# A change to a kernel

A Trainium2 kernel in raw Bass. Each change is traced through the code before it is run; then its result is given, and at the end why.

## The inputs

The reference program's inputs, by name, type and shape:

~~~text
x: float32 [2500, 256]
src: int32 [82500]
dst: int32 [82500]
edge_attr_256: float32 [82500, 256]
L0_gnn_We1: float32 [256, 512]
L0_gnn_be1: float32 [512]
L0_gnn_We2: float32 [512, 256]
L0_gnn_be2: float32 [256]
L0_gnn_Wn1: float32 [256, 512]
L0_gnn_bn1: float32 [512]
L0_gnn_Wn2: float32 [512, 256]
L0_gnn_bn2: float32 [256]
L0_gnn_eps: float32 [1]
~~~

## The kernel

This version passes the check below. Parts that the changes do not touch are left out, as marked.

~~~python
from contextlib import ExitStack
import concourse.bass as bass
from concourse import mybir
ALU = mybir.AluOpType
ACT = mybir.ActivationFunctionType
AX = mybir.AxisListType
F32 = mybir.dt.float32
F32R = mybir.dt.float32r
I32 = mybir.dt.int32
P = 128
NODES = 2500
EDGES = 82500
F = 256
HID = 512
EB = 512
J = EB // P
Q = 32
S = EB // Q
KF = F // P
KH = HID // P
BLOCKS = -(-EDGES // EB)
OVERLAP = BLOCKS * EB - EDGES
WIN = -(-NODES // P)
TAILN = NODES - (WIN - 1) * P
GROUPS = WIN // J
POOL_GROUPS = 3
LOOP = (BLOCKS - 4) // 2
LN_EPS = 1e-5
FAR = 8192
def gnn_program(nc, x, src, dst, edge, We1, be1, We2, be2, Wn1, bn1, Wn2, bn2, eps, out):
    assert WIN % J == 0 and BLOCKS % 2 == 0 and BLOCKS > P and EB == 4 * P
    ctx = ExitStack()
    with ctx:
        def sb(name, shape, dt=F32):
            return ctx.enter_context(nc.sbuf_tensor(name, shape, dt))
        def bank(name, shape):
            return ctx.enter_context(nc.psum_tensor(name, shape, F32))
        def sem(name):
            return ctx.enter_context(nc.semaphore(name))
        htab = nc.dram_tensor("h_rows", (WIN * P, F), F32, kind="Internal").ap()
        wtab = nc.dram_tensor("windows", (2 * P, 4), I32, kind="Internal").ap()
        ltab = nc.dram_tensor("smallest", (2 * P,), I32, kind="Internal").ap()
        h_sb = sb("h_sb", [P, WIN, F])
        acc = sb("acc", [P, WIN, F])
        w1 = {k: [sb(f"w1{k}_{p}", [P, KF, HID], F32R) for p in ("hi", "lo")] for k in ("e", "n")}
        w2 = {k: [sb(f"w2{k}_{p}", [P, KH, F], F32R) for p in ("hi", "lo")] for k in ("e", "n")}
        b1 = {k: sb(f"b1{k}", [P, KH]) for k in ("e", "n")}
        b2 = {k: sb(f"b2{k}", [P, F]) for k in ("e", "n")}
        ep1 = sb("ep1", [P, 1])
# ... lines 50 to 53 left out
        hid = sb("hid", [P, 2, EB])
        hid_hi = [sb(f"hid_hi{i}", [P, KH, EB], F32R) for i in range(2)]
        hid_lo = [sb(f"hid_lo{i}", [P, KH, EB], F32R) for i in range(2)]
        hg = [sb(f"hg{i}", [P, J, F]) for i in range(2)]
# ... lines 58 to 63 left out
        part_id = sb("part_id", [P, 1])
        ident = sb("ident", [P, P])
        dst_i = sb("dst_i", [P, 2, EB], I32)
        dst_f = sb("dst_f", [P, 2, EB])
        src_i, src_f = (
            h_sb[:, 4 * n:4 * n + 4, :].rearrange("p t f -> p (t f)").rearrange("p (c e) -> p c e", c=2)
            for n in range(2))
# ... lines 71 to 81 left out
        dst_col = sb("dst_col", [P, BLOCKS, J])
        mod_col = sb("mod_col", [P, BLOCKS, J])
        src_col = sb("src_col", [P, BLOCKS, J], I32)
        idx_now = [sb(f"idx_now{i}", [P, J], I32) for i in range(2)]
        stats = sb("stats", [P, WIN, 6])
        mv = sb("mv", [P, WIN, 2])
        var_e = sb("var_e", [P, WIN])
        std0 = sb("std0", [P, WIN])
        std1 = sb("std1", [P, WIN])
        std2 = sb("std2", [P, WIN])
        rstd = sb("rstd", [P, WIN])
        eps_t = sb("eps_t", [P, 1])
        mark = sb("mark", [1, 1])
        psT = [bank(f"psT{k}", [P, EB]) for k in range(KF)]
        psH = [bank(f"psH{i}", [P, EB]) for i in range(3)]
        psM = [bank(f"psM{q}", [P, 2, F]) for q in range(2)]
        psA = bank("psA", [P, EB])
        H_BANK = [0, 1, 2, 0]
        x_in = [sem(f"x_in{g}") for g in range(GROUPS)]
        src_in = sem("src_in")
        dst_in = sem("dst_in")
        w_in = [sem(f"w_in{i}") for i in range(4)]
        small_in = sem("small_in")
        e_loaded = [sem(f"e_loaded{i}") for i in range(2)]
        gathered = [sem(f"gathered{i}") for i in range(2)]
# ... lines 107 to 110 left out
        iota_done = sem("iota_done")
# ... lines 112 to 115 left out
        src_float = sem("src_float")
        dst_float = sem("dst_float")
        src_T = sem("src_T")
        dst_T = sem("dst_T")
        src_cols = sem("src_cols")
        dst_cols = sem("dst_cols")
        win_done = sem("win_done")
        ln_var = sem("ln_var")
        ln_sqrt = sem("ln_sqrt")
        ln_z = sem("ln_z")
        acc_relu = sem("acc_relu")
        acc_init = sem("acc_init")
        h_pool = sem("h_pool")
        h_dve = sem("h_dve")
        eps_done = sem("eps_done")
        whi_done = sem("whi_done")
        wlo_done = sem("wlo_done")
        tr_done = sem("tr_done")
        ehi_done = sem("ehi_done")
        elo_done = sem("elo_done")
        t_done = sem("t_done")
# ... lines 137 to 139 left out
        hfull_done = sem("hfull_done")
        hlo_done = sem("hlo_done")
# ... lines 142 to 154 left out
        xb_done = sem("xb_done")
        block = ctx.enter_context(nc.Block())
        def staged(t, k):
            return t[:, :, :].rearrange("p a b -> p (a b)").rearrange("p (k h) -> p k h", k=k)
        def rows(t):
            return t.rearrange("(t p) f -> p t f", p=P)
        W1_IN, W2_IN, WN1_IN, WN2_IN = w_in
        FULLN = (WIN - 1) * P
        @block.sync
        def _(sp):
            sp.wait_ge(pads_done, 3)
            last = BLOCKS - 1 - P
            sp.dma_start(src_i[:, 0, :], src[0:P * EB].rearrange("(s e) -> s e", e=EB)).then_inc(src_in, 16)
            sp.dma_start(src_i[0:last, 1, :],
                         src[P * EB:(BLOCKS - 1) * EB].rearrange("(s e) -> s e", e=EB)).then_inc(src_in, 16)
            sp.dma_start(src_i[last:last + 1, 1, :],
                         src[EDGES - EB:EDGES].rearrange("(o e) -> o e", o=1)).then_inc(src_in, 16)
            def load(par, start):
                for q in range(P // Q):
                    sp.dma_start(e_in[par][q * Q:(q + 1) * Q, :, :],
                                 edge[bass.ds(start, EB), 2 * Q * q:2 * Q * (q + 1)].rearrange(
                                     "(s g) f -> s g f", g=S)).then_inc(e_loaded[par], 16)
            load(0, 0)
            for g in range(GROUPS):
                full = min((g + 1) * EB, FULLN)
                sp.dma_start(acc[:, g * J:full // P, :], rows(x[g * EB:full, :])).then_inc(x_in[g], 16)
            sp.dma_start(acc[0:TAILN, WIN - 1, :], x[FULLN:NODES, :]).then_inc(x_in[GROUPS - 1], 16)
            load(1, EB)
            sp.dma_start(dst_i[:, 0, :], dst[0:P * EB].rearrange("(s e) -> s e", e=EB)).then_inc(dst_in, 16)
            sp.dma_start(dst_i[0:last, 1, :],
                         dst[P * EB:(BLOCKS - 1) * EB].rearrange("(s e) -> s e", e=EB)).then_inc(dst_in, 16)
            sp.dma_start(dst_i[last:last + 1, 1, OVERLAP:EB],
                         dst[(BLOCKS - 1) * EB:EDGES].rearrange("(o e) -> o e", o=1)).then_inc(dst_in, 16)
            for g in range(GROUPS):
                if g < POOL_GROUPS:
                    sp.wait_ge(h_pool, g + 1)
                else:
                    sp.wait_ge(h_dve, g - POOL_GROUPS + 1)
                sp.dma_start(rows(htab[g * EB:(g + 1) * EB, :]), h_sb[:, g * J:(g + 1) * J, :]
                             ).then_inc(htab_out, 16)
            sp.wait_ge(win_done, 4)
            sp.dma_start(wtab.rearrange("(c p) w -> p c w", p=P), win_t[:, :, :]).then_inc(wtab_out, 16)
            with nc.allow_non_contiguous_dma(reason="256 numbers, once"):
                sp.dma_start(ltab.rearrange("(c p) -> p c", p=P), lo_mod[:, :]).then_inc(wtab_out, 16)
            sp.wait_ge(wtab_out, 32)
            sp.dma_start(win_row[:, :], wtab[0:BLOCKS, :].rearrange("(o b) w -> o (b w)", o=1)
                         ).then_inc(wrow_in, 16)
            sp.dma_start(lo_row[:, :], ltab[0:BLOCKS].rearrange("(o b) -> o b", o=1).to_broadcast([P, BLOCKS])
                         ).then_inc(wrow_in, 16)
            with sp.Fori(0, (BLOCKS - 4) // 2) as i:
                for par in range(2):
                    sp.wait_ge(tr_done, 2 * i + par + 1)
                    load(par, (2 * i + par + 2) * EB)
            sp.wait_ge(tr_done, BLOCKS - 3)
            load(0, (BLOCKS - 2) * EB)
            sp.wait_ge(tr_done, BLOCKS - 2)
            load(1, EDGES - EB)
            def x_again(g):
                if g < 2:
                    sp.wait_ge(pre_done, 2 * (BLOCKS - 2 + g) + 2)
                if (g + 1) * J < WIN:
                    sp.dma_start(hg[g % 2][:, :, :], rows(x[g * EB:(g + 1) * EB, :])).then_inc(x_back[g % 2], 16)
                else:
                    sp.dma_start(hg[g % 2][:, 0:J - 1, :], rows(x[g * EB:FULLN, :])).then_inc(x_back[g % 2], 16)
                    sp.dma_start(hg[g % 2][0:TAILN, J - 1, :], x[FULLN:NODES, :]).then_inc(x_back[g % 2], 16)
            x_again(0)
            x_again(1)
            for g in range(GROUPS):
# ... lines 223 to 230 left out
                if g + 2 < GROUPS:
                    x_again(g + 2)
            sp.wait_ge(out_done[0], 16 * GROUPS)
            sp.wait_ge(out_done[1], 16 * (GROUPS + 1))
        @block.gpsimd
        def _(pool):
            nc.gpsimd.iota(part_id[:, :], [[0, 1]], base=0, channel_multiplier=1,
                           allow_small_or_imprecise_dtypes=True).then_inc(iota_done, 1)
            nc.gpsimd.iota(node_id[:, 0:P], [[1, P]], base=0, channel_multiplier=0,
                           allow_small_or_imprecise_dtypes=True).then_inc(iota_done, 1)
            nc.gpsimd.iota(node_id[:, P:WIN * P], [[1, (WIN - 1) * P]], base=P, channel_multiplier=0,
                           allow_small_or_imprecise_dtypes=True).then_inc(iota_wide, 1)
            def gather(b, rnd, par, wait=True):
                if wait:
                    pool.wait_ge(pre_done, 2 * b - 2)
                nc.gpsimd.tensor_copy(idx_now[par][:, :], src_col[:, bass.ds(b, 1), :].rearrange(
                    "p b j -> p (b j)")).then_inc(idx_copied, 1)
                copied = b + 1 if type(b) is int else pool.snap(b + 1)
                pool.wait_ge(idx_copied, copied)
                pool.sem_inc(idx_ready, 1)
                for j in range(J):
                    pool.indirect_dma_start(
                        out=hg[par][:, j, :], out_offset=None, in_=htab,
                        in_offset=bass.IndirectOffsetOnAxis(ap=idx_now[par][:, j:j + 1], axis=0),
                    ).then_inc(gathered[par], 16)
            pool.wait_ge(small_in, 80)
            for g in range(POOL_GROUPS):
                pool.wait_ge(acc_relu, g + 1)
                nc.gpsimd.tensor_tensor(
                    h_sb[:, g * J:(g + 1) * J, :], acc[:, g * J:(g + 1) * J, :],
                    b2["e"][:, :].rearrange("p (o f) -> p o f", o=1).to_broadcast([P, J, F]),
                    ALU.add).then_inc(h_pool, 1)
            pool.wait_ge(src_cols, 2)
            pool.wait_ge(wlo_done, 2)
            pool.wait_ge(htab_out, 16 * GROUPS)
            gather(0, 0, 0, wait=False)
            gather(1, 0, 1, wait=False)
            with pool.Fori(0, (BLOCKS - 2) // 2) as i:
                for par in range(2):
                    gather(2 * i + 2 + par, i + 1, par)
        @block.tensor
        def _(pe):
            pe.wait_ge(ident_done, 1)
            def index_T(tab, banks, ready, done):
                pe.wait_ge(ready, 1)
                for c in range(2):
                    for j in range(J):
                        last = nc.tensor.transpose(
                            banks[c][:, j * P:(j + 1) * P], tab[:, c, j * P:(j + 1) * P], ident[:, :])
                    last.then_inc(done, 1)
            def T(g):
                for k in range(KF):
                    if g > 0:
                        pe.wait_ge(nlo_done, 2 * g + k - 1)
                    for j in range(J):
                        last = nc.tensor.transpose(psT[k][:, j * P:(j + 1) * P],
                                                   acc[:, g * J + j, k * P:(k + 1) * P], ident[:, :])
                    last.then_inc(t_done, 1)
            def M1(b, par, kind, first=False):
                hi, lo = w1[kind]
                if kind == "e":
                    pe.wait_ge(elo_done, b + 1)
                else:
                    pe.wait_ge(nlo_done, 2 * (b - BLOCKS) + 2)
                for m in range(KH):
                    if m == 3:
                        pe.wait_ge(hfull_done, 4 * b + 1)
                    elif not first:
                        pe.wait_ge(hfull_done, 4 * b if m == 0 else 4 * b - 3 + m)
                    ps = psH[H_BANK[m]][:, :]
                    c = slice(m * P, (m + 1) * P)
                    for k in range(KF):
                        nc.tensor.matmul(ps, hi[:, k, c], eT_hi[par][:, k, :], start=(k == 0), stop=False)
                        nc.tensor.matmul(ps, hi[:, k, c], eT_lo[par][:, k, :], start=False, stop=False)
                        last = nc.tensor.matmul(ps, lo[:, k, c], eT_hi[par][:, k, :],
                                                start=False, stop=(k == KF - 1))
                    last.then_inc(m1_done, 1)
            def M2(b, par, kind, first=False):
                hi, lo = w2[kind]
                pe.wait_ge(hlo_done, 4 * b + 4)
                for j in range(J):
                    if j % 2 == 0 and not first:
                        pe.wait_ge(pre_done, 2 * b - 1 + j // 2)
                    ps = psM[j // 2][:, j % 2, :]
                    c = slice(j * P, (j + 1) * P)
                    for k in range(KH):
                        nc.tensor.matmul(ps, hid_hi[par][:, k, c], hi[:, k, :], start=(k == 0), stop=False)
                        nc.tensor.matmul(ps, hid_hi[par][:, k, c], lo[:, k, :], start=False, stop=False)
                        last = nc.tensor.matmul(ps, hid_lo[par][:, k, c], hi[:, k, :],
                                                start=False, stop=(k == KH - 1))
                    last.then_inc(m2_done, 1)
            extra = pe.alloc_register("pe_further_windows")
            pe.reg_mov(extra, 0)
            def sum_window(par, s):
                for j in range(J):
                    nc.tensor.matmul(psA[:, 0:F], s[:, j, :], msg_hi[par][:, j, :], start=(j == 0), stop=False)
                    last = nc.tensor.matmul(psA[:, 0:F], s[:, j, :], msg_lo[par][:, j, :],
                                            start=False, stop=(j == J - 1))
                return last
            def AGG(b, par, first=False):
                more = pe.value_load(win_row[0:1, bass.ds(4 * b + 1, 1)], min_val=0, max_val=WIN - 1)
                before = pe.snap(extra, min_val=0, max_val=BLOCKS * WIN)
                pe.wait_ge(mlo_done, 2 * b + 2)
                pe.wait_ge(sel_done, b + 1)
                if not first:
                    pe.wait_ge(added, b)
                    pe.wait_ge(addedx, before + 1)
                sum_window(par, sel[par]).then_inc(agg_done, 1)
                return before, more
            def AGGX(b, par, state):
                before, more = state
                with pe.If(more > 0):
                    with pe.Fori(1, more + 1) as w:
                        pe.wait_ge(added, b + 1)
                        pe.wait_ge(selx_done, before + w)
                        pe.wait_ge(addedx, before + w)
                        sum_window(par, sel_x).then_inc(aggx_done, 1)
                pe.reg_add(extra, extra, more)
            index_T(src_f, [psA[:, :], psH[2][:, :]], src_float, src_T)
            pe.wait_ge(src_cols, 2)
            pe.wait_ge(wlo_done, 1)
            M1(0, 0, "e", first=True)
            index_T(dst_f, [psM[q][:, :, :].rearrange("p a b -> p (a b)") for q in range(2)],
                    dst_float, dst_T)
            M1(1, 1, "e")
            pe.wait_ge(wlo_done, 2)
            pe.wait_ge(dst_cols, 2)
            M2(0, 0, "e", first=True)
            pe.wait_ge(wrow_in, 32)
            M1(2, 0, "e")
            state = AGG(0, 0, first=True)
            M2(1, 1, "e")
            AGGX(0, 0, state)
            with pe.Fori(0, (BLOCKS - 4) // 2) as i:
                for u in range(2):
                    b = 2 * i + 3 + u
# ... lines 367 to 379 left out
            pe.wait_ge(addedx, n_all + 1)
            pe.wait_ge(wlo_done, 4)
            T(0)
            for g in range(GROUPS + 1):
# ... lines 384 to 391 left out
        def _(act):
# ... lines 393 to 398 left out
            with nc.allow_non_contiguous_dma(reason="512 biases, once"):
                act.dma_start(b1["e"][:, :], be1.rearrange("(m p) -> p m", p=P)).then_inc(small_in, 16)
                act.dma_start(b1["n"][:, :], bn1.rearrange("(m p) -> p m", p=P)).then_inc(small_in, 16)
            for k, b in (("e", be2), ("n", bn2)):
                act.dma_start(b2[k][:, :], b.rearrange("(o f) -> o f", o=1).to_broadcast([P, F])
                              ).then_inc(small_in, 16)
            act.dma_start(eps_t[:, :], eps.rearrange("(o f) -> o f", o=1).to_broadcast([P, 1])
                          ).then_inc(small_in, 16)
            def w_hi(w_sem, loads, stage, k, dest):
                act.wait_ge(w_sem, 16 * loads)
                nc.scalar.copy(dest[:, :, :], staged(stage, k)).then_inc(whi_done, 1)
            def E_HI(b, par, first=False):
                act.wait_ge(tr_done, b + 1)
                if not first:
                    act.wait_ge(m1_done, 4 * b - 4)
                nc.scalar.copy(eT_hi[par][:, :, :], eT[:, :, :]).then_inc(ehi_done, 1)
            def NODE_HI(g):
                for k in range(KF):
                    act.wait_ge(t_done, 2 * g + k + 1)
                    act.wait_ge(m1_done, 4 * (BLOCKS + g) - 4)
                    nc.scalar.copy(eT_hi[g % 2][:, k, :], psT[k][:, :]).then_inc(nhi_done, 1)
            def HIDDEN(b, par, kind, first=0):
                if not first:
                    act.wait_ge(m2_done, 4 * b - 4)
                for m in range(KH):
                    act.wait_ge(m1_done, 4 * b + m + 1)
                    nc.scalar.activation(hid_hi[par][:, m, :], psH[H_BANK[m]][:, :], ACT.Relu,
                                         bias=b1[kind][:, m:m + 1])
                    if first < 2 or m >= 2:
                        act.wait_ge(hlo_done, 4 * b + m - 1)
                    nc.scalar.activation(hid[:, m % 2, :], psH[H_BANK[m]][:, :], ACT.Relu,
                                         bias=b1[kind][:, m:m + 1]).then_inc(hfull_done, 1)
            def MSG_HI(b, par):
                for q in range(2):
                    act.wait_ge(pre_done, 2 * b + q + 1)
                    nc.scalar.activation(msg_hi[par][:, 2 * q:2 * q + 2, :], pre[q][:, :, :], ACT.Relu
                                         ).then_inc(mhi_done, 1)
            w_hi(W1_IN, P // Q, hg[0], KF, w1["e"][0])
            E_HI(0, 0, first=True)
            w_hi(W2_IN, 1, hg[1], KH, w2["e"][0])
            act.wait_ge(ln_var, 1)
            nc.scalar.activation(std0[:, :], var_e[:, :], ACT.Sqrt).then_inc(ln_sqrt, 1)
            for g in range(GROUPS):
                act.wait_ge(ln_z, g + 1)
                nc.scalar.activation(acc[:, g * J:(g + 1) * J, :], h_sb[:, g * J:(g + 1) * J, :], ACT.Relu
                                     ).then_inc(acc_relu, 1)
            act.wait_ge(small_in, 80)
            HIDDEN(0, 0, "e", first=2)
            E_HI(1, 1, first=True)
            act.wait_ge(eps_done, 1)
            for g in range(GROUPS):
                if g < POOL_GROUPS:
                    act.wait_ge(h_pool, g + 1)
                else:
                    act.wait_ge(h_dve, g - POOL_GROUPS + 1)
                nc.scalar.activation(acc[:, g * J:(g + 1) * J, :], acc[:, g * J:(g + 1) * J, :], ACT.Copy,
                                     scale=ep1[:, 0:1]).then_inc(acc_init, 1)
            HIDDEN(1, 1, "e", first=1)
            E_HI(2, 0)
            MSG_HI(0, 0)
            with act.Fori(0, LOOP) as i:
                for u in range(2):
                    b = 2 * i + 2 + u
                    HIDDEN(b, u, "e")
                    E_HI(b + 1, 1 - u)
                    MSG_HI(b - 1, 1 - u)
# ... lines 465 to 467 left out
            MSG_HI(b - 1, 1)
            act.wait_ge(tr_done, BLOCKS)
            act.dma_start(staged(e_in[0], KF), Wn1.rearrange("(k p) h -> p k h", p=P)).then_inc(WN1_IN, 16)
            act.dma_start(staged(e_in[1], KH), Wn2.rearrange("(k p) h -> p k h", p=P)).then_inc(WN2_IN, 16)
            HIDDEN(b + 1, 1, "e")
            MSG_HI(b, 0)
# ... lines 474 to 482 left out
        def _(dve):
            step = [0]
            def chain(ins):
                step[0] += 1
                ins.then_inc(prep, 1)
                dve.wait_ge(prep, step[0])
            nc.vector.memset(src_i[:, 1, :], 0).then_inc(pads_done, 1)
            nc.vector.memset(dst_i[:, 1, :], -1).then_inc(pads_done, 1)
            nc.vector.memset(acc[:, WIN - 1, :], 0.0).then_inc(pads_done, 1)
            dve.wait_ge(iota_done, 2)
            nc.vector.tensor_scalar(ident[:, :], node_id[:, 0:P], part_id[:, 0:1], None, ALU.is_equal
                                    ).then_inc(ident_done, 1)
            def index_float(to, table):
                return nc.vector.tensor_copy(to.rearrange("b c (g s) -> b c g s", s=Q),
                                             table.rearrange("b c (s g) -> b c g s", s=Q))
            def index_cols(banks, col, ready, done):
                for c in range(2):
                    many = min(P, BLOCKS - c * P)
                    dve.wait_ge(ready, c + 1)
                    nc.vector.tensor_copy(col[:, c * P:c * P + many, :],
                                          banks[c].rearrange("p (j b) -> p b j", j=J)[:, 0:many, :]
                                          ).then_inc(done, 1)
            def w_lo(n, stage, k, hi, lo):
                dve.wait_ge(whi_done, n + 1)
                nc.vector.tensor_tensor(lo[:, :, :], staged(stage, k), hi[:, :, :].bitcast(F32), ALU.subtract
                                        ).then_inc(wlo_done, 1)
            def TR(b, rnd, par):
                dve.wait_ge(e_loaded[par], (P // Q) * 16 * (rnd + 1))
                if type(b) is not int or b > 0:
                    dve.wait_ge(elo_done, b)
                nc.vector.transpose(eT[:, :, :].rearrange("p k (g s) -> p g k s", s=Q),
                                    e_in[par][:, :, :].rearrange("p g (k r) -> p g k r", r=Q)
                                    ).then_inc(tr_done, 1)
            def E_LO(b, par, first=False):
                dve.wait_ge(ehi_done, b + 1)
                if not first:
                    dve.wait_ge(m1_done, 4 * b - 4)
                nc.vector.tensor_tensor(eT_lo[par][:, :, :], eT[:, :, :], eT_hi[par][:, :, :].bitcast(F32),
                                        ALU.subtract).then_inc(elo_done, 1)
            def NODE_LO(g):
                for k in range(KF):
                    dve.wait_ge(nhi_done, 2 * g + k + 1)
                    dve.wait_ge(m1_done, 4 * (BLOCKS + g) - 4)
                    nc.vector.tensor_tensor(eT_lo[g % 2][:, k, :], psT[k][:, :],
                                            eT_hi[g % 2][:, k, :].bitcast(F32), ALU.subtract
                                            ).then_inc(nlo_done, 1)
            def HID_LO(b, par, first=False):
                for m in range(KH):
                    dve.wait_ge(hfull_done, 4 * b + m + 1)
                    if m == 0 and not first:
                        dve.wait_ge(m2_done, 4 * b - 4)
                    nc.vector.tensor_tensor(hid_lo[par][:, m, :], hid[:, m % 2, :],
                                            hid_hi[par][:, m, :].bitcast(F32), ALU.subtract).then_inc(hlo_done, 1)
            def MSG(b, rnd, par):
                for q in range(2):
                    dve.wait_ge(m2_done, 4 * b + 2 * q + 2)
                    if q == 0:
                        dve.wait_ge(gathered[par], 16 * J * rnd + 16 * J)
                    nc.vector.tensor_tensor(pre[q][:, :, :], psM[q][:, :, :], hg[par][:, 2 * q:2 * q + 2, :],
                                            ALU.add).then_inc(pre_done, 1)
                for q in range(2):
                    dve.wait_ge(mhi_done, 2 * b + q + 1)
                    nc.vector.scalar_tensor_tensor(msg_lo[par][:, 2 * q:2 * q + 2, :], pre[q][:, :, :], 0.0,
                                                   msg_hi[par][:, 2 * q:2 * q + 2, :].bitcast(F32),
                                                   ALU.max, ALU.subtract).then_inc(mlo_done, 1)
            extra = dve.alloc_register("dve_further_windows")
            dve.reg_mov(extra, 0)
            def select(dest, col, b, start):
                return nc.vector.tensor_tensor(
                    dest[:, :, :],
                    node_id[:, bass.ds(start, P)].rearrange("p (o c) -> p o c", o=1).to_broadcast([P, J, P]),
                    col[:, bass.ds(b, 1), :].rearrange("p o j -> p j o").to_broadcast([P, J, P]),
                    ALU.is_equal)
            def add_window(w):
                a = acc[:, bass.ds(w, 1), :].rearrange("p o f -> p (o f)")
                return nc.vector.tensor_tensor(a, psA[:, 0:F], a, ALU.add)
            def windows(b):
                w_first = dve.value_load(win_row[0:1, bass.ds(4 * b, 1)], min_val=0, max_val=WIN - 1)
                more = dve.value_load(win_row[0:1, bass.ds(4 * b + 1, 1)], min_val=0, max_val=WIN - 1)
                two = dve.value_load(win_row[0:1, bass.ds(4 * b + 2, 1)], min_val=0, max_val=1)
                return w_first, more, two
            further = dve.alloc_register("dve_further_window")
            def window_at(w_first, k):
                dve.reg_add(further, w_first, k)
                return dve.snap(further, min_val=0, max_val=WIN - 1)
            def SEL(b, par, first=False):
                more = dve.value_load(win_row[0:1, bass.ds(4 * b + 1, 1)], min_val=0, max_val=WIN - 1)
                with dve.If(more > 0):
                    w_first = dve.value_load(win_row[0:1, bass.ds(4 * b, 1)], min_val=0, max_val=WIN - 1)
                    if not first:
                        dve.wait_ge(agg_done, b - 1)
                    select(sel[par], dst_col, b, w_first * P).then_inc(sel_done, 1)
                with dve.Else():
                    if not first:
                        dve.wait_ge(agg_done, b - 1)
                    select(sel[par], mod_col, b, 0).then_inc(sel_done, 1)
            def ADD(b, w):
                w_first, _, two = w
                with dve.If(two > 0):
                    both = ((w_first, in_first), (window_at(w_first, 1), in_next))
                    dve.wait_ge(agg_done, b + 1)
                    for w, mask in both:
                        a = acc[:, bass.ds(w, 1), :].rearrange("p o f -> p (o f)")
                        last = nc.vector.scalar_tensor_tensor(a, psA[:, 0:F], mask[:, bass.ds(b, 1)], a,
                                                              ALU.mult, ALU.add)
                    last.then_inc(added, 1)
                with dve.Else():
                    dve.wait_ge(agg_done, b + 1)
                    add_window(w_first).then_inc(added, 1)
            def ADDX(b, w):
                w_first, more, _ = w
                with dve.If(more > 0):
                    before = dve.snap(extra, min_val=0, max_val=BLOCKS * WIN)
                    select(sel_x, dst_col, b, window_at(w_first, 1) * P).then_inc(selx_done, 1)
                    with dve.Fori(1, more + 1) as k:
                        dve.wait_ge(aggx_done, before + k)
                        add_window(window_at(w_first, k)).then_inc(addedx, 1)
                        with dve.If(more > k):
                            select(sel_x, dst_col, b, window_at(w_first, k + 1) * P).then_inc(selx_done, 1)
                dve.reg_add(extra, extra, more)
            dve.wait_ge(src_in, 48)
            index_float(src_f, src_i).then_inc(src_float, 1)
            TR(0, 0, 0)
            w_lo(0, hg[0], KF, *w1["e"])
            index_cols([psA[:, :], psH[2][:, :]], src_col, src_T, src_cols)
            E_LO(0, 0, first=True)
            for g in range(GROUPS):
                dve.wait_ge(x_in[g], 32 if g == GROUPS - 1 else 16)
                for t in range(g * J, (g + 1) * J):
                    last = nc.vector.bn_stats(stats[:, t, :], acc[:, t, :])
            chain(last)
            for t in range(WIN):
                last = nc.vector.bn_aggr(mv[:, t, :], stats[:, t, :])
            chain(last)
            nc.vector.tensor_scalar(var_e[:, :], mv[:, :, 1], LN_EPS, None, ALU.add).then_inc(ln_var, 1)
            w_lo(1, hg[1], KH, *w2["e"])
            dve.wait_ge(ln_sqrt, 1)
            chain(nc.vector.reciprocal(std1[:, :], std0[:, :]))
            chain(nc.vector.tensor_tensor(std1[:, :], std1[:, :], var_e[:, :], ALU.mult))
            chain(nc.vector.tensor_tensor(std1[:, :], std1[:, :], std0[:, :], ALU.add))
            chain(nc.vector.tensor_scalar(std2[:, :], std1[:, :], 0.5, None, ALU.mult))
            chain(nc.vector.reciprocal(rstd[:, :], std2[:, :]))
            dve.wait_ge(src_T, 2)
            for g in range(GROUPS):
                for t in range(g * J, (g + 1) * J):
                    last = nc.vector.tensor_scalar(h_sb[:, t, :], acc[:, t, :], mv[:, t, 0:1], rstd[:, t:t + 1],
                                                   ALU.subtract, ALU.mult)
                last.then_inc(ln_z, 1)
            dve.wait_ge(small_in, 80)
            nc.vector.tensor_scalar(ep1[:, :], eps_t[:, :], 1.0, None, ALU.add).then_inc(eps_done, 1)
            dve.wait_ge(dst_in, 48)
            index_float(dst_f, dst_i).then_inc(dst_float, 1)
            for g in range(POOL_GROUPS, GROUPS):
                dve.wait_ge(acc_relu, g + 1)
                nc.vector.tensor_tensor(
                    h_sb[:, g * J:(g + 1) * J, :], acc[:, g * J:(g + 1) * J, :],
                    b2["e"][:, :].rearrange("p (o f) -> p o f", o=1).to_broadcast([P, J, F]),
                    ALU.add).then_inc(h_dve, 1)
            TR(1, 0, 1)
            HID_LO(0, 0, first=True)
            E_LO(1, 1, first=True)
            index_cols([psM[q][:, :, :].rearrange("p a b -> p (a b)") for q in range(2)],
                       dst_col, dst_T, dst_cols)
            dve.wait_ge(dst_float, 1)
            chain(nc.vector.tensor_scalar(dst_i[:, :, :], dst_i[:, :, :], FAR - 1, None, ALU.bitwise_and))
            nc.vector.tensor_reduce(lim_f[:, :, 0:1], dst_i[:, :, :], AX.X, ALU.min)
            chain(nc.vector.tensor_reduce(lim_f[:, :, 1:2], dst_f[:, :, :], AX.X, ALU.max))
            chain(nc.vector.tensor_copy(lim_i[:, :, :], lim_f[:, :, :]))
            nc.vector.tensor_scalar(win_i[:, :, :], lim_i[:, :, :], 7, None, ALU.arith_shift_right)
            chain(nc.vector.tensor_tensor(wide[:, :, 0:1], lim_f[:, :, 1:2], lim_f[:, :, 0:1], ALU.subtract))
            chain(nc.vector.tensor_scalar(wide[:, :, 1:2], wide[:, :, 0:1], float(P), None, ALU.is_ge))
            nc.vector.tensor_copy(win_t[:, :, 0:1], win_i[:, :, 0:1]).then_inc(win_done, 1)
            nc.vector.scalar_tensor_tensor(lo_mod[:, :], win_i[:, :, 0], -float(P), lim_f[:, :, 0],
                                           ALU.mult, ALU.add).then_inc(win_done, 1)
            chain(nc.vector.tensor_tensor(wide[:, :, 0:1], win_i[:, :, 1:2], win_i[:, :, 0:1], ALU.subtract))
            chain(nc.vector.tensor_tensor(wide[:, :, 1:2], wide[:, :, 0:1], wide[:, :, 1:2], ALU.mult))
            nc.vector.tensor_copy(win_t[:, :, 1:2], wide[:, :, 1:2])
            nc.vector.memset(win_t[:, :, 3:4], 0).then_inc(win_done, 1)
            nc.vector.tensor_tensor(win_t[:, :, 2:3], wide[:, :, 0:1], wide[:, :, 1:2], ALU.subtract
                                    ).then_inc(win_done, 1)
            TR(2, 1, 0)
            HID_LO(1, 1, first=True)
            E_LO(2, 0)
            dst_ci = dst_i[:, :, :].rearrange("p c e -> p (c e)")[:, 0:BLOCKS * J]
            col = dst_col[:, :, :].rearrange("p b j -> p (b j)")
            mod = mod_col[:, :, :].rearrange("p b j -> p (b j)")
            dve.wait_ge(dst_cols, 2)
            chain(nc.vector.tensor_copy(dst_ci, col))
            chain(nc.vector.tensor_scalar(dst_ci, dst_ci, 7, None, ALU.arith_shift_right))
            chain(nc.vector.scalar_tensor_tensor(mod, dst_ci, -float(P), col, ALU.mult, ALU.add))
# ... lines 673 to 678 left out
            dve.wait_ge(wrow_in, 32)
            dve.wait_ge(acc_init, GROUPS)
            nc.vector.tensor_scalar(in_first[:, :], lo_row[:, :], part_id[:, 0:1], None, ALU.is_le)
            chain(nc.vector.tensor_scalar(in_next[:, :], lo_row[:, :], part_id[:, 0:1], None, ALU.is_gt))
# ... lines 683 to 707 left out
            for g in range(GROUPS + 1):
# ... lines 709 to 711 left out
                if g < GROUPS:
                    dve.wait_ge(x_back[g % 2], 16 * (g // 2 + 1 + (g == GROUPS - 1)))
                    xb = hg[g % 2][:, :, :]
                    nc.vector.tensor_tensor(
                        xb, xb, b2["n"][:, :].rearrange("p (o f) -> p o f", o=1).to_broadcast([P, J, F]),
                        ALU.add).then_inc(xb_done, 1)
                    HID_LO(b, b % 2)
                if g > 0:
# ... lines 720 to 727 left out
_INS = ["x", "src", "dst", "edge_attr_256", "L0_gnn_We1", "L0_gnn_be1", "L0_gnn_We2", "L0_gnn_be2",
        "L0_gnn_Wn1", "L0_gnn_bn1", "L0_gnn_Wn2", "L0_gnn_bn2", "L0_gnn_eps"]
def kernel(**inputs):
# ... lines 731 to 736 left out
    for name in _INS:
        a = _np.ascontiguousarray(inputs[name])
        arrays[f"in_{name}_dram"] = a
        args.append(nc.dram_tensor(f"in_{name}_dram", a.shape, _mybir.dt.from_np(a.dtype), kind="ExternalInput").ap())
    args.append(nc.dram_tensor("out_0_dram", (NODES, F), _mybir.dt.float32, kind="ExternalOutput").ap())
# ... lines 742 to 745 left out
~~~

## The check

Each version is built for the chip and then run in the instruction-level simulator with its race detector on. The run must end, and the outputs must be finite and agree with the reference within bounds. A version can fail by a data race, a semaphore race, a deadlock, NaN or inf, wrong values, a read of memory that it has not written, or a refusal by the build. The simulator fills memory that was never written with NaN and refuses most reads of bytes that still belong to an earlier tile. The race detector takes semaphore waits and drains, with what follows from them, as order. Queue order serves between TensorE's matmuls and transposes, except in the row-tile case below; on another engine it does not order a compute instruction's write after an earlier compute instruction's read, whatever the distance. It also counts as data races, when nothing orders them, two engines on one PSUM bank and 32-partition quadrant, reads included; two matmuls from different row tiles of one tiling mode into one bank and quadrant; and two Pool instructions in which different Q7 cores both read or both write the same 16 partitions, the cores being counted from each operand's start partition. A wait on an engine's compute instruction covers its earlier compute instructions. Most reads of SBUF or PSUM bytes last written under another tensor's name are refused, padding included.

## Change 1, to the kernel above

~~~diff
--- before.py
+++ after.py
@@ -23,7 +23,7 @@
 WIN = -(-NODES // P)
 TAILN = NODES - (WIN - 1) * P
 GROUPS = WIN // J
-POOL_GROUPS = 3
+DVE_GROUPS = 3
 LOOP = (BLOCKS - 4) // 2
 LN_EPS = 1e-5
 FAR = 8192
@@ -91,12 +91,15 @@
         std2 = sb("std2", [P, WIN])
         rstd = sb("rstd", [P, WIN])
         eps_t = sb("eps_t", [P, 1])
+        warm = sb("warm", [P, 1])
         mark = sb("mark", [1, 1])
         psT = [bank(f"psT{k}", [P, EB]) for k in range(KF)]
         psH = [bank(f"psH{i}", [P, EB]) for i in range(3)]
         psM = [bank(f"psM{q}", [P, 2, F]) for q in range(2)]
         psA = bank("psA", [P, EB])
         H_BANK = [0, 1, 2, 0]
+        src_banks = [psM[q][:, :, :].rearrange("p a b -> p (a b)") for q in range(2)]
+        dst_banks = [psT[k][:, :] for k in range(KF)]
         x_in = [sem(f"x_in{g}") for g in range(GROUPS)]
         src_in = sem("src_in")
         dst_in = sem("dst_in")
@@ -122,11 +125,13 @@
         win_done = sem("win_done")
         ln_var = sem("ln_var")
         ln_sqrt = sem("ln_sqrt")
-        ln_z = sem("ln_z")
+        rstd_done = sem("rstd_done")
+        z_pool = sem("z_pool")
+        z_dve = sem("z_dve")
+        h_pool = sem("h_pool")
+        h_dve = sem("h_dve")
         acc_relu = sem("acc_relu")
         acc_init = sem("acc_init")
-        h_pool = sem("h_pool")
-        h_dve = sem("h_dve")
         eps_done = sem("eps_done")
         whi_done = sem("whi_done")
         wlo_done = sem("wlo_done")
@@ -158,6 +163,15 @@
             return t[:, :, :].rearrange("p a b -> p (a b)").rearrange("p (k h) -> p k h", k=k)
         def rows(t):
             return t.rearrange("(t p) f -> p t f", p=P)
+        def normalise(engine, g):
+            for t in range(g * J, (g + 1) * J):
+                last = engine.tensor_scalar(acc[:, t, :], acc[:, t, :], mv[:, t, 0:1], rstd[:, t:t + 1],
+                                            ALU.subtract, ALU.mult)
+            return last
+        def row_to_gather(engine, g):
+            return engine.scalar_tensor_tensor(
+                h_sb[:, g * J:(g + 1) * J, :], acc[:, g * J:(g + 1) * J, :], 0.0,
+                b2["e"][:, :].rearrange("p (o f) -> p o f", o=1).to_broadcast([P, J, F]), ALU.max, ALU.add)
         W1_IN, W2_IN, WN1_IN, WN2_IN = w_in
         FULLN = (WIN - 1) * P
         @block.sync
@@ -179,19 +193,23 @@
                 full = min((g + 1) * EB, FULLN)
                 sp.dma_start(acc[:, g * J:full // P, :], rows(x[g * EB:full, :])).then_inc(x_in[g], 16)
             sp.dma_start(acc[0:TAILN, WIN - 1, :], x[FULLN:NODES, :]).then_inc(x_in[GROUPS - 1], 16)
-            load(1, EB)
             sp.dma_start(dst_i[:, 0, :], dst[0:P * EB].rearrange("(s e) -> s e", e=EB)).then_inc(dst_in, 16)
             sp.dma_start(dst_i[0:last, 1, :],
                          dst[P * EB:(BLOCKS - 1) * EB].rearrange("(s e) -> s e", e=EB)).then_inc(dst_in, 16)
             sp.dma_start(dst_i[last:last + 1, 1, OVERLAP:EB],
                          dst[(BLOCKS - 1) * EB:EDGES].rearrange("(o e) -> o e", o=1)).then_inc(dst_in, 16)
+            load(1, EB)
+            sp.wait_ge(tr_done, 1)
+            load(0, 2 * EB)
             for g in range(GROUPS):
-                if g < POOL_GROUPS:
-                    sp.wait_ge(h_pool, g + 1)
+                if g < DVE_GROUPS:
+                    sp.wait_ge(h_dve, g + 1)
                 else:
-                    sp.wait_ge(h_dve, g - POOL_GROUPS + 1)
+                    sp.wait_ge(h_pool, g - DVE_GROUPS + 1)
                 sp.dma_start(rows(htab[g * EB:(g + 1) * EB, :]), h_sb[:, g * J:(g + 1) * J, :]
                              ).then_inc(htab_out, 16)
+            sp.wait_ge(tr_done, 2)
+            load(1, 3 * EB)
             sp.wait_ge(win_done, 4)
             sp.dma_start(wtab.rearrange("(c p) w -> p c w", p=P), win_t[:, :, :]).then_inc(wtab_out, 16)
             with nc.allow_non_contiguous_dma(reason="256 numbers, once"):
@@ -201,10 +219,10 @@
                          ).then_inc(wrow_in, 16)
             sp.dma_start(lo_row[:, :], ltab[0:BLOCKS].rearrange("(o b) -> o b", o=1).to_broadcast([P, BLOCKS])
                          ).then_inc(wrow_in, 16)
-            with sp.Fori(0, (BLOCKS - 4) // 2) as i:
+            with sp.Fori(0, (BLOCKS - 6) // 2) as i:
                 for par in range(2):
-                    sp.wait_ge(tr_done, 2 * i + par + 1)
-                    load(par, (2 * i + par + 2) * EB)
+                    sp.wait_ge(tr_done, 2 * i + par + 3)
+                    load(par, (2 * i + par + 4) * EB)
             sp.wait_ge(tr_done, BLOCKS - 3)
             load(0, (BLOCKS - 2) * EB)
             sp.wait_ge(tr_done, BLOCKS - 2)
@@ -253,13 +271,21 @@
                         out=hg[par][:, j, :], out_offset=None, in_=htab,
                         in_offset=bass.IndirectOffsetOnAxis(ap=idx_now[par][:, j:j + 1], axis=0),
                     ).then_inc(gathered[par], 16)
+            for n, (stage, k, (hi, lo)) in enumerate(((hg[0], KF, w1["e"]), (hg[1], KH, w2["e"]))):
+                pool.wait_ge(whi_done, n + 1)
+                nc.gpsimd.tensor_tensor(lo[:, :, :], staged(stage, k), hi[:, :, :].bitcast(F32), ALU.subtract
+                                        ).then_inc(wlo_done, 1)
+            for m in range(KH):
+                pool.wait_ge(hfull_done, m + 1)
+                nc.gpsimd.tensor_tensor(hid_lo[0][:, m, :], hid[:, m % 2, :],
+                                        hid_hi[0][:, m, :].bitcast(F32), ALU.subtract).then_inc(hlo_done, 1)
+            pool.wait_ge(rstd_done, 1)
+            for g in range(DVE_GROUPS, GROUPS):
+                normalise(nc.gpsimd, g).then_inc(z_pool, 1)
             pool.wait_ge(small_in, 80)
-            for g in range(POOL_GROUPS):
-                pool.wait_ge(acc_relu, g + 1)
-                nc.gpsimd.tensor_tensor(
-                    h_sb[:, g * J:(g + 1) * J, :], acc[:, g * J:(g + 1) * J, :],
-                    b2["e"][:, :].rearrange("p (o f) -> p o f", o=1).to_broadcast([P, J, F]),
-                    ALU.add).then_inc(h_pool, 1)
+            for g in range(DVE_GROUPS, GROUPS):
+                pool.wait_ge(z_pool, g - DVE_GROUPS + 1)
+                row_to_gather(nc.gpsimd, g).then_inc(h_pool, 1)
             pool.wait_ge(src_cols, 2)
             pool.wait_ge(wlo_done, 2)
             pool.wait_ge(htab_out, 16 * GROUPS)
@@ -346,18 +372,16 @@
                         pe.wait_ge(addedx, before + w)
                         sum_window(par, sel_x).then_inc(aggx_done, 1)
                 pe.reg_add(extra, extra, more)
-            index_T(src_f, [psA[:, :], psH[2][:, :]], src_float, src_T)
-            pe.wait_ge(src_cols, 2)
+            index_T(src_f, src_banks, src_float, src_T)
             pe.wait_ge(wlo_done, 1)
             M1(0, 0, "e", first=True)
-            index_T(dst_f, [psM[q][:, :, :].rearrange("p a b -> p (a b)") for q in range(2)],
-                    dst_float, dst_T)
+            index_T(dst_f, dst_banks, dst_float, dst_T)
             M1(1, 1, "e")
             pe.wait_ge(wlo_done, 2)
-            pe.wait_ge(dst_cols, 2)
+            pe.wait_ge(src_cols, 2)
             M2(0, 0, "e", first=True)
+            M1(2, 0, "e")
             pe.wait_ge(wrow_in, 32)
-            M1(2, 0, "e")
             state = AGG(0, 0, first=True)
             M2(1, 1, "e")
             AGGX(0, 0, state)
@@ -417,10 +441,10 @@
                     act.wait_ge(t_done, 2 * g + k + 1)
                     act.wait_ge(m1_done, 4 * (BLOCKS + g) - 4)
                     nc.scalar.copy(eT_hi[g % 2][:, k, :], psT[k][:, :]).then_inc(nhi_done, 1)
-            def HIDDEN(b, par, kind, first=0):
+            def HIDDEN(b, par, kind, first=0, chunks=range(KH)):
                 if not first:
                     act.wait_ge(m2_done, 4 * b - 4)
-                for m in range(KH):
+                for m in chunks:
                     act.wait_ge(m1_done, 4 * b + m + 1)
                     nc.scalar.activation(hid_hi[par][:, m, :], psH[H_BANK[m]][:, :], ACT.Relu,
                                          bias=b1[kind][:, m:m + 1])
@@ -433,28 +457,33 @@
                     act.wait_ge(pre_done, 2 * b + q + 1)
                     nc.scalar.activation(msg_hi[par][:, 2 * q:2 * q + 2, :], pre[q][:, :, :], ACT.Relu
                                          ).then_inc(mhi_done, 1)
+            def ACC_INIT(g):
+                if g < DVE_GROUPS:
+                    act.wait_ge(h_dve, g + 1)
+                else:
+                    act.wait_ge(h_pool, g - DVE_GROUPS + 1)
+                a = acc[:, g * J:(g + 1) * J, :]
+                nc.scalar.activation(a, a, ACT.Relu).then_inc(acc_relu, 1)
+                act.wait_ge(acc_relu, g + 1)
+                nc.scalar.activation(a, a, ACT.Copy, scale=ep1[:, 0:1]).then_inc(acc_init, 1)
+            act.wait_ge(iota_done, 1)
+            nc.scalar.activation(warm[:, :], part_id[:, :], ACT.Sqrt)
             w_hi(W1_IN, P // Q, hg[0], KF, w1["e"][0])
             E_HI(0, 0, first=True)
             w_hi(W2_IN, 1, hg[1], KH, w2["e"][0])
+            act.wait_ge(small_in, 80)
+            HIDDEN(0, 0, "e", first=2)
             act.wait_ge(ln_var, 1)
             nc.scalar.activation(std0[:, :], var_e[:, :], ACT.Sqrt).then_inc(ln_sqrt, 1)
-            for g in range(GROUPS):
-                act.wait_ge(ln_z, g + 1)
-                nc.scalar.activation(acc[:, g * J:(g + 1) * J, :], h_sb[:, g * J:(g + 1) * J, :], ACT.Relu
-                                     ).then_inc(acc_relu, 1)
-            act.wait_ge(small_in, 80)
-            HIDDEN(0, 0, "e", first=2)
             E_HI(1, 1, first=True)
+            HIDDEN(1, 1, "e", first=1, chunks=(0, 1))
             act.wait_ge(eps_done, 1)
-            for g in range(GROUPS):
-                if g < POOL_GROUPS:
-                    act.wait_ge(h_pool, g + 1)
-                else:
-                    act.wait_ge(h_dve, g - POOL_GROUPS + 1)
-                nc.scalar.activation(acc[:, g * J:(g + 1) * J, :], acc[:, g * J:(g + 1) * J, :], ACT.Copy,
-                                     scale=ep1[:, 0:1]).then_inc(acc_init, 1)
-            HIDDEN(1, 1, "e", first=1)
+            for g in range(DVE_GROUPS):
+                ACC_INIT(g)
+            HIDDEN(1, 1, "e", first=1, chunks=(2, 3))
             E_HI(2, 0)
+            for g in range(DVE_GROUPS, GROUPS):
+                ACC_INIT(g)
             MSG_HI(0, 0)
             with act.Fori(0, LOOP) as i:
                 for u in range(2):
@@ -603,46 +632,42 @@
             dve.wait_ge(src_in, 48)
             index_float(src_f, src_i).then_inc(src_float, 1)
             TR(0, 0, 0)
-            w_lo(0, hg[0], KF, *w1["e"])
-            index_cols([psA[:, :], psH[2][:, :]], src_col, src_T, src_cols)
-            E_LO(0, 0, first=True)
             for g in range(GROUPS):
                 dve.wait_ge(x_in[g], 32 if g == GROUPS - 1 else 16)
                 for t in range(g * J, (g + 1) * J):
                     last = nc.vector.bn_stats(stats[:, t, :], acc[:, t, :])
+                if g == 0:
+                    E_LO(0, 0, first=True)
             chain(last)
             for t in range(WIN):
                 last = nc.vector.bn_aggr(mv[:, t, :], stats[:, t, :])
             chain(last)
             nc.vector.tensor_scalar(var_e[:, :], mv[:, :, 1], LN_EPS, None, ALU.add).then_inc(ln_var, 1)
-            w_lo(1, hg[1], KH, *w2["e"])
+            index_cols(src_banks, src_col, src_T, src_cols)
+            dve.wait_ge(dst_in, 48)
+            index_float(dst_f, dst_i).then_inc(dst_float, 1)
+            TR(1, 0, 1)
             dve.wait_ge(ln_sqrt, 1)
             chain(nc.vector.reciprocal(std1[:, :], std0[:, :]))
             chain(nc.vector.tensor_tensor(std1[:, :], std1[:, :], var_e[:, :], ALU.mult))
             chain(nc.vector.tensor_tensor(std1[:, :], std1[:, :], std0[:, :], ALU.add))
             chain(nc.vector.tensor_scalar(std2[:, :], std1[:, :], 0.5, None, ALU.mult))
-            chain(nc.vector.reciprocal(rstd[:, :], std2[:, :]))
-            dve.wait_ge(src_T, 2)
-            for g in range(GROUPS):
-                for t in range(g * J, (g + 1) * J):
-                    last = nc.vector.tensor_scalar(h_sb[:, t, :], acc[:, t, :], mv[:, t, 0:1], rstd[:, t:t + 1],
-                                                   ALU.subtract, ALU.mult)
-                last.then_inc(ln_z, 1)
+            nc.vector.reciprocal(rstd[:, :], std2[:, :]).then_inc(rstd_done, 1)
+            E_LO(1, 1, first=True)
             dve.wait_ge(small_in, 80)
             nc.vector.tensor_scalar(ep1[:, :], eps_t[:, :], 1.0, None, ALU.add).then_inc(eps_done, 1)
-            dve.wait_ge(dst_in, 48)
-            index_float(dst_f, dst_i).then_inc(dst_float, 1)
-            for g in range(POOL_GROUPS, GROUPS):
-                dve.wait_ge(acc_relu, g + 1)
-                nc.vector.tensor_tensor(
-                    h_sb[:, g * J:(g + 1) * J, :], acc[:, g * J:(g + 1) * J, :],
-                    b2["e"][:, :].rearrange("p (o f) -> p o f", o=1).to_broadcast([P, J, F]),
-                    ALU.add).then_inc(h_dve, 1)
-            TR(1, 0, 1)
-            HID_LO(0, 0, first=True)
-            E_LO(1, 1, first=True)
-            index_cols([psM[q][:, :, :].rearrange("p a b -> p (a b)") for q in range(2)],
-                       dst_col, dst_T, dst_cols)
+            dve.wait_ge(rstd_done, 1)
+            dve.wait_ge(src_T, 2)
+            for g in range(DVE_GROUPS + 1):
+                if g < DVE_GROUPS:
+                    normalise(nc.vector, g).then_inc(z_dve, 1)
+                if g > 0:
+                    dve.wait_ge(z_dve, g)
+                    row_to_gather(nc.vector, g - 1).then_inc(h_dve, 1)
+            index_cols(dst_banks, dst_col, dst_T, dst_cols)
+            dve.wait_ge(hlo_done, KH)
+            HID_LO(1, 1, first=True)
+            TR(2, 1, 0)
             dve.wait_ge(dst_float, 1)
             chain(nc.vector.tensor_scalar(dst_i[:, :, :], dst_i[:, :, :], FAR - 1, None, ALU.bitwise_and))
             nc.vector.tensor_reduce(lim_f[:, :, 0:1], dst_i[:, :, :], AX.X, ALU.min)
@@ -660,8 +685,6 @@
             nc.vector.memset(win_t[:, :, 3:4], 0).then_inc(win_done, 1)
             nc.vector.tensor_tensor(win_t[:, :, 2:3], wide[:, :, 0:1], wide[:, :, 1:2], ALU.subtract
                                     ).then_inc(win_done, 1)
-            TR(2, 1, 0)
-            HID_LO(1, 1, first=True)
             E_LO(2, 0)
             dst_ci = dst_i[:, :, :].rearrange("p c e -> p (c e)")[:, 0:BLOCKS * J]
             col = dst_col[:, :, :].rearrange("p b j -> p (b j)")
~~~

### Trace

1. Hunks in order.
- `POOL_GROUPS` becomes `DVE_GROUPS = 3`. `warm` [P,1] is added. `src_banks` is psM[0..1] and `dst_banks` is psT[0..1] (formerly psA/psH[2] and psM).
- Semaphores: `ln_z` goes; `rstd_done`, `z_pool`, `z_dve` come.
- Helpers `normalise` (in place on acc) and `row_to_gather` (acc to h_sb, max then add) are added.
- SP: `load(1, EB)` goes after dst; `load(0, 2*EB)` and `load(1, 3*EB)` are hoisted; the loop shrinks.
- Pool: takes w_lo 0 and 1, hid_lo of block 0, and groups 3 and 4.
- PE: new banks, `src_cols`/`dst_cols` waits changed, `wrow_in` wait moved behind `M1(2)`.
- ACT: warm Sqrt, HIDDEN(0) before the LN sqrt, HIDDEN(1) split, `ACC_INIT`.
- DVE: reordered prologue, no w_lo 0/1, no HID_LO(0), TR(1) and TR(2) earlier.

2. Constants: BLOCKS = 162, WIN = 20, GROUPS = 5, J = 4. DVE has groups 0..2 (tiles 0..11) and Pool groups 3 and 4 (tiles 12..19). SP waits `h_dve` 1,2,3, then `h_pool` 1,2, which matches the increments.

3. SP loads. e_in[0] gets block 0, then after tr_done >= 1 block 2. e_in[1] gets block 1, then after tr_done >= 2 block 3. Loop i=0: tr_done 3 loads block 4, tr_done 4 loads block 5. Middle i=40: tr_done 83 loads 84. Last i=77: par 1 waits 158 and loads 159. Then 159 loads 160, and 160 loads the last. Each block is loaded once. Can an e_loaded wait be met by a later load? TR(0) waits 64 on e_loaded[0], and the next load needs tr_done 1, so no. TR(2,1,0) waits 128: two loads.

4. Banks. Source transposes write psM[0], then psM[1]; `index_cols(src_banks, ...)` reads each after src_T 1 and 2, so PE and DVE are never in one bank. The next writer is M2(0), behind `pe.wait_ge(src_cols, 2)`. Target transposes write psT; DVE reads them after dst_T. PE no longer waits for dst_cols. Who rewrites psT? First T(0), after `pe.wait_ge(addedx, n_all + 1)`. Each AGG also waits on `sel_done`, incremented by DVE in SEL after its wait for wrow_in, which follows index_cols in DVE order. That orders the read before T(0). M1(0) uses psH, which now has no earlier user.

5. Pool w_lo: `pool.wait_ge(whi_done, n + 1)` orders staging and the hi half. hg is rewritten by gathers after `pool.wait_ge(wlo_done, 2)`, and ACT's reads of hg are covered by whi_done 2. PE waits wlo_done 1 before M1(0) and 2 before M2(0). Increments 3 and 4 belong to the node weights: ACT issues their loads only after `tr_done, BLOCKS`, so Pool's two are long past and no wait has two sources.

6. hid_lo of block 0 on Pool. It waits hfull_done m+1, which covers the earlier hid_hi activation on ACT. HIDDEN(0) with first=2: m=2 waits hlo_done 1, m=3 waits 2. HIDDEN(1): m=0 waits 3, m=1 waits 4, m=2 waits 5, m=3 waits 6. Can DVE's hlo_done increments mix with Pool's? `dve.wait_ge(hlo_done, KH)` precedes HID_LO(1), so the first four are all Pool's. M2(0) waits 4. HID_LO(2) rewrites hid_lo[0] after m2_done 4, ordered after Pool's write through M2(0).

7. Operand legality on Pool. All operands are SBUF and start at partition 0, so each Q7 core keeps its own partitions. tensor_tensor has F32 inputs and an F32R output, as DVE had. tensor_scalar takes two F32 [P,1] scalars, of one dtype. scalar_tensor_tensor on GpSimd is new; the Trainium skill does not say it is missing there. That leaves a residual risk but no printed rule against it.

8. LN chain. bn_stats runs for g=0..4 with E_LO(0) inside after g=0; `last` still names the final bn_stats, so `chain(last)` holds. E_LO(0) needs ehi_done 1, from ACT's E_HI(0). rstd increments `rstd_done`; both users wait for it, which also covers mv and the bn_stats reads of acc before the in-place normalise. The x loads were waited for by DVE before rstd, so Pool inherits them. var_e is reread by DVE after ln_sqrt, with ACT having waited ln_var.

9. h_sb aliasing. src_i is tiles 0..3 and src_f tiles 4..7. DVE writes them in row_to_gather(0) and (1) after `dve.wait_ge(src_T, 2)`, so the PE reads are over; DVE's own index_float reads are covered by its waits on prep. Pool writes tiles 12..19, away from both views. Lines 71 to 81 are left out and are not guessed at.

10. acc. Group g: normalise, z_dve g+1, then row_to_gather after a wait for z_dve g+1; Pool does the same with z_pool. ACC_INIT waits h_dve or h_pool, applies Relu in place, waits for acc_relu g+1, and scales by ep1 after eps_done. The value is relu(z)(1+eps) and h_sb holds max(z,0)+b2, as before. DVE adds only after acc_init 5.

11. eT. TR(1) waits elo_done 1; E_LO(0) had waited ehi_done 1, so both readers are done. TR(2) waits elo_done 2, likewise. E_HI(2) waits tr_done 3 and m1_done 4. E_LO(2) waits ehi_done 3 and m1_done 4.

12. Is there a cycle? ACT: HIDDEN(0) needs M1(0), which needs wlo_done 1 (Pool) and elo_done 1. M1(0) m=3 needs hfull 1, given after m1_done 1. HIDDEN(0) m=2 needs Pool's hlo 1, whose predecessor w_lo(1) needs whi_done 2, issued earlier on ACT. The LN sqrt follows. DVE before ln_sqrt waits src_T, dst_in and e_loaded[1], none behind ACT's sqrt. E_HI(1) needs TR(1), before DVE's ln_sqrt wait. E_LO(1) lets M1(1) run after index_T(dst), whose dst_float came earlier.

13. HIDDEN(1) chunks 0,1 need m1_done 5,6 and hlo 3,4. ACC_INIT(0..2) needs only eps_done and h_dve from other engines, both from DVE. DVE then reads dst banks and HID_LO(1) m=0,1 raises hlo to 6; ACT chunks 2,3 proceed, and DVE m=2,3 follow. M1(2) needs elo_done 3, hfull 8, and for m=3 hfull 9. That needs HIDDEN(2) behind MSG_HI(0), which needs pre_done from MSG(0). MSG(0) needs M2(0), already issued before M1(2), and the gathers, which need htab_out 80, free of M1(2). MSG(0)'s place on DVE is left out. M1(2) no longer waits for wrow_in, and AGG(0) still waits 32 before its value_load.

14. The warm Sqrt reads part_id after `iota_done, 1`. The first iota writes part_id and Pool's queue is FIFO, so the first increment is its. Inputs are 0..127, finite; warm is never read. `warm` itself holds 4 bytes per partition; the space total cannot be formed from printed lines.

15. Weighing: no race, double-source semaphore or cycle was found. The riskiest new access is the shared hid/hid_lo/hlo_done hand-over between Pool and DVE, closed by `dve.wait_ge(hlo_done, KH)`. What remains is the acceptance of the Pool operations. The forecast is that the version passes.

Verdict before the run: it passes the check (chance of passing: 80 in 100).

### Result

The version was refused by the build.

~~~text
ValueError: I-229: Engine Pool is invalid for TensorScalarPtr instruction. Must be DVE. A scalar_tensor_tensor runs only on the Vector engine (DVE), and the compiler refuses the program. Use nc.vector.scalar_tensor_tensor
  line 765, in kernel: gnn_program(nc, *args)
  line 253, in gnn_program: @block.gpsimd
  line 288, in _: row_to_gather(nc.gpsimd, g).then_inc(h_pool, 1)
  line 172, in row_to_gather: return engine.scalar_tensor_tensor(
~~~

## Trying a fix

The message says that Pool cannot run `scalar_tensor_tensor`, which exists only on the Vector engine. Change 1 wrote `row_to_gather` for either engine, and its Pool loop calls it with `nc.gpsimd` for groups 3 and 4, the first time Pool is given that operation. Trace step 7 saw the risk but accepted it. The DVE call for groups 0 to 2 is legal, and every other printed `scalar_tensor_tensor` is on `nc.vector`. A repair must give Pool max(z, 0) + b2 by other operations. `tensor_scalar`, which the build already accepted in `normalise`, can write the max into `h_sb`; the former `tensor_tensor` can add b2 in place. The add reads what the max wrote, so a semaphore must separate them. Moving both groups to DVE would undo the split.

~~~diff
--- before.py
+++ after.py
@@ -129,4 +129,5 @@
         z_pool = sem("z_pool")
         z_dve = sem("z_dve")
+        relu_pool = sem("relu_pool")
         h_pool = sem("h_pool")
         h_dve = sem("h_dve")
@@ -286,5 +287,11 @@
             for g in range(DVE_GROUPS, GROUPS):
                 pool.wait_ge(z_pool, g - DVE_GROUPS + 1)
-                row_to_gather(nc.gpsimd, g).then_inc(h_pool, 1)
+                h_rows = h_sb[:, g * J:(g + 1) * J, :]
+                nc.gpsimd.tensor_scalar(h_rows, acc[:, g * J:(g + 1) * J, :], 0.0, None, ALU.max
+                                        ).then_inc(relu_pool, 1)
+                pool.wait_ge(relu_pool, g - DVE_GROUPS + 1)
+                nc.gpsimd.tensor_tensor(
+                    h_rows, h_rows, b2["e"][:, :].rearrange("p (o f) -> p o f", o=1).to_broadcast([P, J, F]),
+                    ALU.add).then_inc(h_pool, 1)
             pool.wait_ge(src_cols, 2)
             pool.wait_ge(wlo_done, 2)
~~~

Pool now issues only operation kinds that the build has accepted there. `relu_pool` reaches 1 and 2, one wait for each, and `h_pool` still rises once per group after the add, so the SP stores and `ACC_INIT` keep their order. The add works in place on tiles 12 to 19, from partition 0. One semaphore is new. The main risk is a second fault in the reordered prologue that the refusal hid; none was found. Chance of passing: 82 in 100.

The patched version passed the check.

The run confirms that Pool accepts an immediate max and an in-place add. Until this run the build had accepted `tensor_scalar` there only in `normalise`, whose scalars are `[P, 1]` operands. The patch cures the fault for the check; no chip run was made. It gives up the fused operation: two Pool instructions with a wait per group. Moving only the fused call to DVE, behind `z_pool`, would have left `normalise` on Pool, so "A repair must give Pool max(z, 0) + b2 by other operations" is too strong; that version was not run.

## Why change 1 failed

The rule that decides the case is stated by the message: a `scalar_tensor_tensor` belongs to the Vector engine, and a program that puts one on another engine is refused while it is built. Before the change these lines were safe because ACT wrote the Relu of `h_sb` into `acc` and Pool, or DVE for groups 3 and 4, then added `b2["e"]` by a plain `tensor_tensor`, so no fused operation was needed.

On a chip. The build refuses this version, so no program exists and nothing reaches a chip.

The trace in hindsight. Step 7 went wrong. It reached the exact place, then left it as "a residual risk but no printed rule against it". Not having found a rule was taken as permission. The printed code gave a warning, though not a proof: the starting kernel's printed `scalar_tensor_tensor` calls are on `nc.vector`, while its Pool block did the same bias add by `nc.gpsimd.tensor_tensor`, with the Relu left to ACT. Step 15 named the `hlo_done` hand-over as the riskiest access, and still forecast a pass with the acceptance of the Pool operations open; that forecast was wrong.

Step 8 holds: `E_LO(0)` sits inside the `bn_stats` loop with its own increment, and `chain(last)` waits on the last `bn_stats`. The semaphore counts of steps 2, 3 and 6 agree with the code on a recount, and the patched version passed with them unchanged.

To carry over. When a change moves work to another engine, or passes the engine as an argument to a shared helper, check each instruction for each engine that calls it; a fused `scalar_tensor_tensor` is accepted only on the Vector engine, while `tensor_tensor` and `tensor_scalar` were accepted on Pool here.
